# Split softmax pieces and staged transposes of the probabilities for the first and last tile, and per-bank release of the score banks

A Trainium2 kernel in raw Bass, reviewed for correctness before it was run.

## The reference

~~~python
import numpy as np
import jax
import jax.numpy as jnp
def _softmax(x, axis=-1):
    return jax.nn.softmax(x, axis=axis)
def _gelu(x):
    return jax.nn.gelu(x, approximate=True)
def _silu(x):
    return jax.nn.silu(x)
def _sigmoid(x):
    return jax.nn.sigmoid(x)
def _layernorm(x, axis=-1, eps=1e-05):
    m = jnp.mean(x, axis=axis, keepdims=True)
    v = jnp.var(x, axis=axis, keepdims=True)
    return (x - m) / jnp.sqrt(v + eps)
def _scatter_add(tgt, idx, src, axis=0):
    return tgt.at[idx].add(src)
def _segment_sum(src, seg, n):
    return jax.ops.segment_sum(src, seg, n)
kernel_name = 'mk_flamingo_gated_d1_seqx_r2_0164e8'
def setup_inputs(seed: int=0):
    np.random.seed(seed)
    _w = jnp.asarray
    def _rec_inputs():
        import jax
        import jax.numpy as jnp
        _rk = jax.random.key(seed)
        x = -0.0003929 + 0.9999 * jax.random.normal(jax.random.fold_in(_rk, 1), (4, 2048, 512), jnp.float32)
        _lenS = 2048 - jax.random.randint(jax.random.fold_in(_rk, 7), (4,), 0, max(1, 2048 // 4) + 1, jnp.int32)
        _lenS2 = 77 - jax.random.randint(jax.random.fold_in(_rk, 8), (4,), 0, max(1, 77 // 4) + 1, jnp.int32)
        _ctx_768P = jax.random.normal(jax.random.fold_in(_rk, 11), (4, 16, 384), jnp.float32)
        _ctx_768c = jax.random.dirichlet(jax.random.fold_in(_rk, 511), 0.3 * jnp.ones((16,), jnp.float32), (4, 77))
        _ctx_768t = jnp.einsum('bsk,bkd->bsd', _ctx_768c, _ctx_768P)
        _ctx_768t = _ctx_768t * jax.lax.rsqrt(jnp.mean(jnp.square(_ctx_768t)) + 1e-12) * 0.953939
        ctx_768 = 2.09791e-05 + 1.00001 * (_ctx_768t + 0.3 * jax.random.normal(jax.random.fold_in(_rk, 611), (4, 77, 384), jnp.float32))
        _g = jax.random.normal(jax.random.fold_in(_rk, 9001), (2, 1), jnp.float32)
        _g = jnp.sign(_g) * jnp.maximum(jnp.abs(_g), 1.0) + (_g == 0) * 1.0
        g_xattn = _g[0]
        g_ffn = _g[1]
        return (x, ctx_768, g_xattn, g_ffn)
    x, ctx_768, g_xattn, g_ffn = _rec_inputs()
    def _L0_xattn_setup():
        import jax, jax.numpy as jnp
        import numpy as np
        HEADS = 16
        DIM_HEAD = 64
        SCALE = DIM_HEAD ** (-0.5)
        key = jax.random.key(seed)
        ks = jax.random.split(key, 7)
        B, SQ, SKV, QD, CD, ID = (4, 2048, 512, 512, 384, HEADS * DIM_HEAD)
        s = lambda d: 1.0 / np.sqrt(d)
        return {'x': jax.random.normal(ks[0], (B, SQ, QD), jnp.float32), 'context': jax.random.normal(ks[1], (B, SKV, CD), jnp.float32), 'Wq': jax.random.normal(ks[2], (QD, ID), jnp.float32) * s(QD), 'Wk': jax.random.normal(ks[3], (CD, ID), jnp.float32) * s(CD), 'Wv': jax.random.normal(ks[4], (CD, ID), jnp.float32) * s(CD), 'Wo': jax.random.normal(ks[5], (ID, QD), jnp.float32) * s(ID), 'bo': jnp.zeros((QD,), jnp.float32)}
    _L0_xattn_all = _L0_xattn_setup()
    _L0_xattn_in = {k: v for k, v in _L0_xattn_all.items() if k in ('Wq', 'Wk', 'Wv', 'Wo', 'bo')}
    del _L0_xattn_all
    def _L0_ffn_setup():
        import jax, jax.numpy as jnp
        import numpy as np
        NUM_OPS, B, T, D = (8, 8, 256, 512)
        key = jax.random.key(seed)
        k1, k2, k3, k4 = jax.random.split(key, 4)
        x = jax.random.normal(k1, (B, T, D), dtype=jnp.float32)
        W = jax.random.normal(k2, (NUM_OPS, D, D), dtype=jnp.float32) * 0.02
        b = jnp.zeros((NUM_OPS, D), dtype=jnp.float32)
        logits = 0.001 * jax.random.normal(k3, (NUM_OPS,), dtype=jnp.float32)
        u = jax.random.uniform(k4, (NUM_OPS,), dtype=jnp.float32, minval=1e-06, maxval=1.0 - 1e-06)
        return {'x': x, 'W': W, 'b': b, 'logits': logits, 'u': u}
    _L0_ffn_all = _L0_ffn_setup()
    _L0_ffn_in = {k: v for k, v in _L0_ffn_all.items() if k in ('W', 'b', 'logits', 'u')}
    del _L0_ffn_all
    return {'x': x, 'ctx_768': ctx_768, 'g_xattn': g_xattn, 'g_ffn': g_ffn, 'L0_xattn_Wq': _L0_xattn_in['Wq'], 'L0_xattn_Wk': _L0_xattn_in['Wk'], 'L0_xattn_Wv': _L0_xattn_in['Wv'], 'L0_xattn_Wo': _L0_xattn_in['Wo'], 'L0_xattn_bo': _L0_xattn_in['bo'], 'L0_ffn_W': _L0_ffn_in['W'], 'L0_ffn_b': _L0_ffn_in['b'], 'L0_ffn_logits': _L0_ffn_in['logits'], 'L0_ffn_u': _L0_ffn_in['u']}
def reference(x, ctx_768, g_xattn, g_ffn, L0_xattn_Wq, L0_xattn_Wk, L0_xattn_Wv, L0_xattn_Wo, L0_xattn_bo, L0_ffn_W, L0_ffn_b, L0_ffn_logits, L0_ffn_u):
    import jax
    import jax.numpy as jnp
    def _L0_xattn_ref(x, context, Wq, Wk, Wv, Wo, bo):
        import jax, jax.numpy as jnp
        import numpy as np
        HEADS = 16
        DIM_HEAD = 64
        SCALE = DIM_HEAD ** (-0.5)
        b, sq, _ = x.shape
        def split_heads(t):
            return t.reshape(b, -1, HEADS, DIM_HEAD).transpose(0, 2, 1, 3)
        q = split_heads(x @ Wq)
        k = split_heads(context @ Wk)
        v = split_heads(context @ Wv)
        sim = jnp.einsum('bhid,bhjd->bhij', q, k) * SCALE
        attn = jax.nn.softmax(sim, axis=-1)
        out = jnp.einsum('bhij,bhjd->bhid', attn, v)
        out = out.transpose(0, 2, 1, 3).reshape(b, sq, HEADS * DIM_HEAD)
        return out @ Wo + bo
    def _L0_ffn_ref(x, W, b, logits, u):
        import jax, jax.numpy as jnp
        import numpy as np
        NUM_OPS, B, T, D = (8, 8, 256, 512)
        gumbel = -jnp.log(-jnp.log(u))
        idx = jnp.argmax(jax.nn.log_softmax(logits) + gumbel)
        out = jnp.einsum('btd,de->bte', x, W[idx]) + b[idx]
        return out
    x = x + jnp.tanh(g_xattn[0]) * _L0_xattn_ref(_layernorm(x, axis=-1), ctx_768, L0_xattn_Wq, L0_xattn_Wk, L0_xattn_Wv, L0_xattn_Wo, L0_xattn_bo)
    x = x + jnp.tanh(g_ffn[0]) * _L0_ffn_ref(_layernorm(x, axis=-1), L0_ffn_W, L0_ffn_b, L0_ffn_logits, L0_ffn_u)
    return x
_drawn_inputs = setup_inputs
def setup_inputs(seed=0):
    import zlib
    import numpy as np
    out = dict(_drawn_inputs(seed))
    spreads = {'L0_xattn_bo': (0.0, 0.1), 'L0_ffn_b': (0.0, 0.1)}
    factors = {}
    for name, (base, spread) in spreads.items():
        noise = np.random.default_rng([zlib.crc32(name.encode()), seed]).standard_normal(out[name].shape)
        drawn = base * np.exp(spread * noise) if base else spread * noise
        out[name] = jnp.asarray(drawn.astype(out[name].dtype))
    for name, factor in factors.items():
        out[name] = (out[name] * factor).astype(out[name].dtype)
    return out
~~~

## The kernel before

This version passed the check below.

Parts that the change does not touch are left out, as marked.

~~~python
from contextlib import ExitStack
import concourse.bass as bass
from concourse import mybir
ALU = mybir.AluOpType
ACT = mybir.ActivationFunctionType
AX = mybir.AxisListType
F32 = mybir.dt.float32
F16 = mybir.dt.float16
U32 = mybir.dt.uint32
P = 128
HEADS = 16
DH = 64
EPS = 1e-5
OPERAND_BITS = 10
FOLD_BITS = -13
XN_BITS = 8
PROB_BITS = 14
WF_BITS = 13
def flamingo_layer(nc, x, ctx_in, g_xattn, g_ffn, wq, wk, wv, wo, bo, ffn_w, ffn_b, logits, u, out):
    B, SQ, D = x.shape
    _, J, CD = ctx_in.shape
    ID = HEADS * DH
    HJ = HEADS * J
    NOPS = ffn_w.shape[0]
    KT = D // P
    CT = CD // P
    HP = ID // P
    BJ = B * J
    NQ = SQ // P
    NC = -(-HJ // P)
    BODY = (NC - 1) * P
    TAIL = HJ - BODY
    TH = TAIL // 2
    LOW = NC * P
    KEYS = 2 * NC * P
    assert TAIL % 2 == 0 and TAIL + TH <= P
    HB = 512 // J
    BANKS = [(h, min(h + HB, HEADS)) for h in range(0, HEADS, HB)]
    NT = B * NQ
    FIRST = 6
    LOOPS = (NT - 3 - FIRST) // B
    assert B == 4 and D == 512 and len(BANKS) == 3
    with ExitStack() as stack:
        def sb(name, shape, dt=F32):
            return stack.enter_context(nc.sbuf_tensor(name, shape, dt))
        def sem(name):
            return stack.enter_context(nc.semaphore(name))
        A_WORDS = KT * B * HJ
        VW_WORDS = KT * B * KEYS // 2
        SLOT_WORDS = B * KEYS // 2
        DIAG_WORDS = 2 * BJ * HP
        LOOP_WORDS = SLOT_WORDS + DIAG_WORDS + HP * D
# ... lines 53 to 62 left out
        class Carve:
            def __init__(self, base):
                self.base, self.at = base, 0
            def take(self, words):
                self.at += words
                return self.base[:, self.at - words:self.at]
        slots_at = A_WORDS - (KT - 1) * SLOT_WORDS
        slots = big[:, slots_at:A_WORDS + SLOT_WORDS].bitcast(F16).rearrange("p (t b n) -> p t b n", t=KT, b=B)
# ... lines 71 to 95 left out
        def blocks_of(words):
            return words.bitcast(F16).rearrange("p (s h b e n) -> p s h b e n", s=2, h=HP, b=B, e=2)
        v_diag = blocks_of(vw_arena[:, (KT - 1) * SLOT_WORDS:(KT - 1) * SLOT_WORDS + DIAG_WORDS])
        k_diag = blocks_of(arena[:, SLOT_WORDS:SLOT_WORDS + DIAG_WORDS])
# ... lines 100 to 112 left out
        probs = c.take(HJ)
        ps = c.take(KEYS // 2).bitcast(F16)
        pT = c.take(KEYS // 2).bitcast(F16).rearrange("p (c n) -> p c n", n=P)
        bias = c.take(2 * D).rearrange("p (k n) -> p k n", k=2)
        wf_split = c.take(KT * D).bitcast(F16).rearrange("p (s k n) -> p s k n", s=2, k=KT)
        assert c.at <= LOOP_WORDS, c.at
        amax, pow2, scl = cst[:, 0:8], cst[:, 8:16], cst[:, 16:24]
        WQ, VV, WO, KK, WF = range(5)
# ... lines 121 to 129 left out
        banks = stack.enter_context(nc.psum_tensor("banks", [P, 8, 512], F32))
        s_ps = banks[:, 0:3, :]
        o_ps, f_ps = banks[:, 3, :], banks[:, 4, :]
        ctx_loaded = sem("ctx_loaded")
        wv_loaded, wo_loaded, wq_loaded, wk_loaded = ([sem(f"{w}_loaded{n}") for n in range(2)] for w in ("wv", "wo", "wq", "wk"))
        wf_loaded, small_loaded, gates_loaded, bias_loaded = sem("wf_loaded"), sem("small_loaded"), sem("gates_loaded"), sem("bias_loaded")
        ident_zero, ident_ready, diag_zeroed, pads_set = sem("ident_zero"), sem("ident_ready"), sem("diag_zeroed"), sem("pads_set")
        ctxT_done, ctxT_copied = sem("ctxT_done"), sem("ctxT_copied")
        k_done, k_copied, v_done, v_copied = sem("k_done"), sem("k_copied"), sem("v_done"), sem("v_copied")
        amax_ready, amax_shared, pow2_ready, scale_ready = sem("amax_ready"), sem("amax_shared"), sem("pow2_ready"), sem("scale_ready")
        wqT_done, wqT_hi, wqT_lo = sem("wqT_done"), sem("wqT_hi"), sem("wqT_lo")
        k_hi, k_lo, v_hi, v_lo = sem("k_hi"), sem("k_lo"), sem("v_hi"), sem("v_lo")
        wo_hi, wo_scaled_ready, wo_lo, wf_hi, wf_lo = sem("wo_hi"), sem("wo_scaled_ready"), sem("wo_lo"), sem("wf_hi"), sem("wf_lo")
        k_scaled_ready, wo_part, wq_part, wf_part, v_part, k_part = sem("k_scaled_ready"), sem("wo_part"), sem("wq_part"), sem("wf_part"), sem("v_part"), sem("k_part")
        a_done, a_hi, a_lo = sem("a_done"), sem("a_hi"), sem("a_lo")
        vwT_done, vwT_hi, vwT_tail, vwT_lo = sem("vwT_done"), sem("vwT_hi"), sem("vwT_tail"), sem("vwT_lo")
        vw_turned, vw_turned_end = [sem(f"vw_turned{t}") for t in range(KT)], sem("vw_turned_end")
        pick_step, idx_ready, gate_ready = sem("pick_step"), sem("idx_ready"), sem("gate_ready")
        exp_scale_ready, o_scale_ready, f_scale_ready, bias_ready = (
            sem("exp_scale_ready"), sem("o_scale_ready"), sem("f_scale_ready"), sem("bias_ready"))
        consts_set = sem("consts_set")
        x_loaded, x_first = [sem(f"x_loaded{r}") for r in range(2)], sem("x_first")
        turn_due = sem("turn_due")
        out_stored = [sem(f"out_stored{r}") for r in range(2)]
        x_stats, x_var, ve1_ready, x_rstd, xn_ready, res_ready = (
            sem("x_stats"), sem("x_var"), sem("ve1_ready"), sem("x_rstd"), sem("xn_ready"), sem("res_ready"))
        x_hi, x_lo, xT_turned = sem("x_hi"), sem("x_lo"), sem("xT_turned")
        s_done, mx_ready, shifted, exp_done = sem("s_done"), sem("mx_ready"), sem("shifted"), sem("exp_done")
        sum_ready, rsum_ready, p_ready, p_hi, p_lo, pT_turned, pad_zeroed = (
            sem("sum_ready"), sem("rsum_ready"), sem("p_ready"), sem("p_hi"), sem("p_lo"), sem("pT_turned"), sem("pad_zeroed"))
        p_tail = sem("p_tail")
        o_done, x2_ready, x2_stats, x2_var, ve2_ready, x2_rstd, x2n_ready, x2b_ready = (
            sem("o_done"), sem("x2_ready"), sem("x2_stats"), sem("x2_var"), sem("ve2_ready"), sem("x2_rstd"), sem("x2n_ready"), sem("x2b_ready"))
        x2_hi, x2_lo, x2T_turned, f_done, out_ready = (
            sem("x2_hi"), sem("x2_lo"), sem("x2T_turned"), sem("f_done"), sem("out_ready"))
        block = stack.enter_context(nc.Block())
        def tile(q, b, lag):
            return q + (b + lag) // B, (b + lag) % B
        def valid(q):
            return not isinstance(q, int) or 0 <= q < NQ
        def nth(q, b, per=1):
            return q * (B * per) + b * per
        def positive(q, b, back):
            return not isinstance(q, int) or q * B + b - back >= 0
        def pieces(q, b):
            alone = isinstance(q, int) and q * B + b in (0, NT - 1)
            return [(k, k + 1) for k in range(len(BANKS))] if alone else [(0, len(BANKS))]
        def pieces_done(q, b, piece):
            first = isinstance(q, int) and (q, b) == (0, 0)
            return nth(q, b) + (0 if first else len(BANKS) - 1) + pieces(q, b).index(piece) + 1
        def heads_of(piece):
            return BANKS[piece[0]][0], BANKS[piece[1] - 1][1]
        def last_ffn(q, b):
            return isinstance(q, int) and q * B + b == NT - 1
        def steps(eng, step):
            for n in range(FIRST):
                step(*tile(0, 0, n))
            with eng.Fori(FIRST // B, FIRST // B + LOOPS) as q:
                for n in range(B):
                    step(*tile(q, FIRST % B, n))
            for n in range(FIRST + LOOPS * B, NT + 3):
                step(*tile(0, 0, n))
        PW = 2 * J
        def half_pair(u):
            return banks[:, u % 8, :].rearrange("p (b n) -> p b n", b=2)[:, :, 0:PW]
        def pair_banks(h):
            return banks[:, 2 * h % 8:2 * h % 8 + 2, :].rearrange("p g (b n) -> p (g b) n", b=2)[:, :, 0:PW]
        def half_blocks(diag, s, h, g):
            return diag[:, s, h, 2 * g:2 * g + 2, :, :].rearrange("p b e n -> p (b e n)")
        def low_pieces(h):
            for start, stop, to in ((0, BODY, LOW), (BODY, BODY + TH, TAIL), (BODY + TH, HJ, LOW + TAIL - TH)):
                lo, hi = max(start, h * PW), min(stop, (h + 1) * PW)
                if lo < hi:
                    yield lo - h * PW, hi - h * PW, lo + to
        LOWS = [sum(len(list(low_pieces(g))) for g in range(h)) for h in range(HP + 1)]
        def slot(t, cols):
            return slots[:, bass.ds(t, 1), :, cols].rearrange("p o b n -> p (o b) n")
        def low(lo, value, scale, hi):
            return nc.vector.scalar_tensor_tensor(out=lo, in0=value, scalar=scale, in1=hi, op0=ALU.mult, op1=ALU.subtract)
        def one_head(diag, rows, s, e):
            return diag[rows, s, :, :, e, :].rearrange("p h b n -> p (h b) n")
        def by_batch(data, rows):
            return data[rows, :, :].rearrange("p h (b n) -> p (h b) n", b=B)
        @block.sync
        def _(sp):
# ... lines 215 to 233 left out
            sp.dma_start(wf_raw, ffn_w[bass.ds(op, 1), :, :].rearrange("o (k p) n -> p (o k) n", p=P)).then_inc(wf_loaded, 16)
            def due(semaphore, count):
                sp.wait_ge(semaphore, count)
                sp.sem_inc(turn_due, 1)
            def turn_x(q1, b1):
                due(x_lo, nth(q1, b1) + 1)
                if positive(q1, b1, 1):
                    due(s_done, nth(q1, b1, len(BANKS)))
                sp.dma_start_transpose(xT.rearrange("p s k n -> p (s k) n"),
                                       xs.rearrange("p s n -> p (s n)")).then_inc(xT_turned, 16)
# ... lines 244 to 250 left out
            for t in range(KT):
# ... lines 252 to 258 left out
                for b in range(B):
# ... lines 260 to 263 left out
                    sp.dma_start_transpose(vw[:, t, b, :, :], slots[:, t, b, :]).then_inc(
                        vw_turned_end if t == KT - 1 and b >= 2 else vw_turned[t], 16)
            sp.wait_ge(a_done, KT * HP)
            sp.dma_start(bias[:, 0, :], bo.rearrange("(a n) -> a n", a=1).to_broadcast([P, D])).then_inc(bias_loaded, 16)
            sp.dma_start(bias[:, 1, :], ffn_b[bass.ds(op, 1), :].to_broadcast([P, D])).then_inc(bias_loaded, 16)
            for t in range(KT):
                sp.wait_ge(vw_turned[t], 16 * (B if t < KT - 1 else 2))
            sp.wait_ge(vw_turned_end, 16 * 2)
            def step(q, b):
                q1, b1 = tile(q, b, 1)
                q2, b2 = tile(q, b, -2)
                q3, b3 = tile(q, b, -3)
                ql, bl = tile(q, b, 3)
                def store():
                    sp.wait_ge(out_ready, nth(q3, b3) + 1)
                    sp.dma_start(out[b3, bass.ds(q3 * P, P), :], outb[:, b3 % 2, :]).then_inc(out_stored[b3 % 2], 16)
                if valid(q3) and valid(q):
                    store()
                if valid(q2):
                    if positive(q2, b2, 1) and not last_ffn(q2, b2):
                        due(f_done, nth(q2, b2))
                    due(x2_lo, nth(q2, b2) + 1)
                    turned = xT if last_ffn(q2, b2) else x2T
                    sp.dma_start_transpose(turned.rearrange("p s k n -> p (s k) n"),
                                           x2s.rearrange("p s n -> p (s n)")).then_inc(x2T_turned, 16)
                if valid(q3) and not valid(q):
                    store()
                if valid(q1):
                    turn_x(q1, b1)
                if isinstance(q, int) and (q, b) == (0, 0):
                    load_x(0, 2)
                if valid(ql):
                    load_x(ql, bl)
                if valid(q):
                    if positive(q, b, 1):
                        due(o_done, nth(q, b))
                    else:
                        sp.wait_ge(pad_zeroed, 1)
                    due(p_tail, nth(q, b) + 1)
                    due(p_lo, pieces_done(q, b, pieces(q, b)[-1]))
                    sp.dma_start_transpose(pT, ps).then_inc(pT_turned, 16)
            steps(sp, step)
            for r in range(2):
                sp.wait_ge(out_stored[r], 16 * (NT // 2))
        @block.gpsimd
        def _(pool):
            nc.gpsimd.memset(ident[:, :], 0.0).then_inc(ident_zero, 1)
            pool.wait_ge(ident_zero, 1)
            nc.gpsimd.affine_select(out=ident[:, :], in_=ident[:, :], compare_op=ALU.not_equal, fill=1.0, base=0,
                                    pattern=[[-1, P]], channel_multiplier=1).then_inc(ident_ready, 1)
            pool.dma_start(gate_in[:, 0:1], g_xattn.rearrange("(a n) -> a n", a=1).to_broadcast([P, 1])).then_inc(gates_loaded, 16)
            pool.dma_start(gate_in[:, 1:2], g_ffn.rearrange("(a n) -> a n", a=1).to_broadcast([P, 1])).then_inc(gates_loaded, 16)
            nc.gpsimd.memset(neg_half, -0.5).then_inc(consts_set, 1)
            nc.gpsimd.memset(eps, EPS).then_inc(consts_set, 1)
            pool.wait_ge(consts_set, 2)
            def x_scale(q1, b1):
                pool.wait_ge(x_var, nth(q1, b1) + 1)
                nc.gpsimd.tensor_tensor(ve1, mv1[:, 1:2], eps, ALU.add).then_inc(ve1_ready, 1)
                pool.wait_ge(ve1_ready, nth(q1, b1) + 1)
                nc.gpsimd.tensor_tensor(rstd1, ve1, neg_half, ALU.pow).then_inc(x_rstd, 1)
            nc.gpsimd.memset(v_diag.rearrange("p s h b e n -> p (s h b e n)").bitcast(U32), 0).then_inc(diag_zeroed, 1)
            x_scale(0, 0)
            nc.gpsimd.memset(k_diag.rearrange("p s h b e n -> p (s h b e n)").bitcast(U32), 0).then_inc(diag_zeroed, 1)
            def share(k):
                pool.wait_ge(amax_ready, k + 1)
                nc.gpsimd.partition_all_reduce(amax_all[:, k:k + 1], amax[:, k:k + 1], P,
                                               bass.bass_isa.ReduceOp.max).then_inc(amax_shared, 1)
            def output_low(t):
                cols = slice(t * P, (t + 1) * P)
# ... lines 333 to 348 left out
            pool.wait_ge(xT_turned, 16)
            nc.gpsimd.memset(slots.rearrange("p t b (s n) -> p (t b s) n", s=2)[:, :, BODY + TAIL + TH:LOW], 0.0).then_inc(pads_set, 1)
            for t in range(KT // 2, KT):
                output_low(t)
# ... lines 353 to 356 left out
            for e in range(2):
                rows = slice(DH * e, DH * e + DH)
                pool.wait_ge(*((wo_lo, KT) if e == 0 else (k_lo, e)))
                pool.wait_ge(k_hi, 4 * e + 4)
                nc.gpsimd.tensor_tensor(one_head(k_diag, rows, 1, e), by_batch(k_scaled, rows), one_head(k_diag, rows, 0, e),
                                        ALU.subtract).then_inc(k_lo, 1)
            def residual(q1, b1):
                if positive(q1, b1, 4):
                    pool.wait_ge(out_ready, nth(q1, b1) - 3)
                nc.gpsimd.tensor_tensor(res[:, b1, :], xin[:, b1 % 2, :], bias[:, 0, :], ALU.add).then_inc(res_ready, 1)
            pool.wait_ge(k_lo, 2)
            x_scale(0, 1)
            pool.wait_ge(a_done, KT * HP)
            nc.gpsimd.memset(ps.rearrange("p (s n) -> p s n", s=2)[:, :, BODY + TAIL + TH:LOW], 0.0).then_inc(pad_zeroed, 1)
            pool.wait_ge(bias_loaded, 32)
            pool.wait_ge(gate_ready, 1)
# ... lines 373 to 377 left out
            def step(q, b):
# ... lines 379 to 385 left out
                if valid(q1):
                    if not isinstance(q, int) or nth(q1, b1) > 1:
                        x_scale(q1, b1)
                    residual(q1, b1)
                if isinstance(q, int) and (q, b) == (0, 0):
                    share(WF)
                if valid(q2):
# ... lines 393 to 396 left out
        def _(act):
# ... lines 398 to 409 left out
            def blocks_high(diag, data, k, e, h0, h1):
                rows = slice(DH * e, DH * e + DH)
                return nc.scalar.activation(diag[rows, 0, h0:h1, :, e, :].rearrange("p h b n -> p (h b) n"),
                                            data[rows, h0:h1, :].rearrange("p h (b n) -> p (h b) n", b=B),
                                            ACT.Copy, scale=scl[rows, k:k + 1])
            def x_high(q1, b1):
                act.wait_ge(xn_ready, nth(q1, b1) + 1)
                if positive(q1, b1, 1):
                    act.wait_ge(xT_turned, nth(q1, b1, 16))
                nc.scalar.activation(xs[:, 0, :], xn, ACT.Copy, scale=2.0 ** XN_BITS).then_inc(x_hi, 1)
# ... lines 420 to 450 left out
            def fold_v_high(t):
                for h in range(HP):
# ... lines 453 to 455 left out
                    n = (t * HP + h - 2) // 3
                    if n < 8 and (t * HP + h - 2) % 3 == 0:
                        if n == 0:
                            act.wait_ge(scale_ready, KK + 1)
                            act.wait_ge(diag_zeroed, 2)
                        blocks_high(k_diag, kT, KK, n // 4, n % 4 * 2, n % 4 * 2 + 2).then_inc(k_hi, 1)
                act.wait_ge(vwT_hi, t * HP + HP)
                nc.scalar.copy(slot(t, slice(LOW + BODY, LOW + BODY + TAIL)), slot(t, slice(BODY, HJ))).then_inc(vwT_tail, 1)
            for t in range(KT):
                if t == KT - 1:
                    act.wait_ge(xT_turned, 16)
                fold_v_high(t)
            act.wait_ge(gates_loaded, 32)
            nc.scalar.activation(gates, gate_in, ACT.Tanh).then_inc(gate_ready, 1)
            for k in range(KT):
                act.wait_ge(vw_turned[min(k, KT - 2)], 16 * B)
                for h in range(HP):
                    act.wait_ge(a_done, k * HP + h + 1)
                    nc.scalar.activation(a_split[:, k, 0, :, h * PW:(h + 1) * PW], pair_banks(h), ACT.Copy,
                                         scale=2.0 ** FOLD_BITS).then_inc(a_hi, 1)
            act.wait_ge(exp_scale_ready, 1)
            def step(q, b):
                q1, b1 = tile(q, b, 1)
                q2, b2 = tile(q, b, -2)
                if valid(q2):
                    act.wait_ge(x2n_ready, nth(q2, b2) + 1)
                    if positive(q2, b2, 1):
                        act.wait_ge(x2T_turned, nth(q2, b2, 16))
                    nc.scalar.activation(x2s[:, 0, :], x2n, ACT.Copy, scale=2.0 ** XN_BITS).then_inc(x2_hi, 1)
                first = isinstance(q, int) and (q, b) == (0, 0)
                if first:
                    x_high(q1, b1)
                if valid(q):
                    exponentials(q, b, 0)
                if valid(q1) and not first:
                    x_high(q1, b1)
                if valid(q):
                    exponentials(q, b, 1)
                    *early, last = pieces(q, b)
                    for piece in early[:1]:
                        probs_high(q, b, piece)
                    exponentials(q, b, 2)
                    for piece in early[1:] + [last]:
                        probs_high(q, b, piece)
                    act.wait_ge(p_hi, pieces_done(q, b, last))
                    nc.scalar.copy(ps.rearrange("p (s n) -> p s n", s=2)[:, :, HJ:HJ + TH],
                                   ps[:, BODY:HJ].rearrange("p (s n) -> p s n", s=2)).then_inc(p_tail, 1)
                    if isinstance(q, int) and (q, b) == (0, 1):
                        act.wait_ge(scale_ready, WF + 1)
                        nc.scalar.activation(wf_split[:, 0, :, :], wf_raw, ACT.Copy, scale=scl[:, WF:WF + 1]).then_inc(wf_hi, 1)
            NB = len(BANKS)
            def exponentials(q, b, k):
                cols = slice(BANKS[k][0] * J, BANKS[k][1] * J)
                act.wait_ge(shifted, nth(q, b, NB) + k + 1)
                nc.scalar.activation(probs[:, cols], probs[:, cols], ACT.Exp, scale=exp_scale).then_inc(exp_done, 1)
            def probs_high(q, b, piece):
                h0, h1 = heads_of(piece)
                act.wait_ge(p_ready, pieces_done(q, b, piece))
                if piece[0] == 0 and positive(q, b, 1):
                    act.wait_ge(pT_turned, nth(q, b, 16))
                elif piece[0] == 0:
                    act.wait_ge(pad_zeroed, 1)
                nc.scalar.activation(ps[:, h0 * J:h1 * J], probs[:, h0 * J:h1 * J], ACT.Copy,
                                     scale=2.0 ** PROB_BITS).then_inc(p_hi, 1)
            steps(act, step)
        @block.vector
        def _(dve):
            draw_logits, shifted_logits = pick[0:1, 0:8], pick[0:1, 16:24]
            dve.wait_ge(small_loaded, 32)
            nc.vector.reduce_max(pick[0:1, 34:35], draw_logits, AX.X).then_inc(pick_step, 1)
            dve.wait_ge(pick_step, 1)
            nc.vector.tensor_scalar(shifted_logits, draw_logits, pick[0:1, 34:35], None, ALU.subtract).then_inc(pick_step, 1)
            dve.wait_ge(pick_step, 6)
            nc.vector.tensor_scalar(pick[0:1, 56:64], shifted_logits, pick[0:1, 33:34], None, ALU.subtract).then_inc(pick_step, 1)
            dve.wait_ge(pick_step, 7)
            nc.vector.tensor_tensor(pick[0:1, 64:72], pick[0:1, 56:64], pick[0:1, 48:56], ALU.subtract).then_inc(pick_step, 1)
            dve.wait_ge(pick_step, 8)
            nc.vector.max(pick[0:1, 72:80], pick[0:1, 64:72]).then_inc(pick_step, 1)
            dve.wait_ge(pick_step, 9)
            nc.vector.max_index(pick_idx[0:1, :], pick[0:1, 72:80], pick[0:1, 64:72]).then_inc(idx_ready, 1)
            def power_of_two_scale(k, bits):
                dve.wait_ge(amax_shared, k + 1)
                nc.vector.tensor_scalar(amax[:, k:k + 1], amax_all[:, k:k + 1], 1e-30, None, ALU.max).then_inc(pow2_ready, 1)
                dve.wait_ge(pow2_ready, 3 * k + 1)
                nc.vector.tensor_scalar(pow2[:, k:k + 1].bitcast(U32), amax[:, k:k + 1].bitcast(U32), 0x7F800000, None,
                                        ALU.bitwise_and).then_inc(pow2_ready, 1)
                dve.wait_ge(pow2_ready, 3 * k + 2)
                nc.vector.tensor_scalar(pow2[:, k:k + 1], pow2[:, k:k + 1], 2.0 ** -bits, None, ALU.mult).then_inc(pow2_ready, 1)
                dve.wait_ge(pow2_ready, 3 * k + 3)
# ... lines 545 to 557 left out
            def x_moments(q1, b1):
                if positive(q1, b1, 1):
                    dve.wait_ge(x_loaded[b1 % 2], (q1 * 2 + b1 // 2 + 1) * 16)
                else:
                    dve.wait_ge(x_first, 16)
                nc.vector.bn_stats(bn1, xin[:, b1 % 2, :]).then_inc(x_stats, 1)
# ... lines 564 to 645 left out
            NB = len(BANKS)
            def by_head(ap):
                return ap.rearrange("p (h n) -> p h n", n=J)
            def step(q, b):
                q1, b1 = tile(q, b, 1)
# ... lines 651 to 653 left out
                def maxima(k):
                    h0, h1 = BANKS[k]
                    dve.wait_ge(s_done, nth(q, b, NB) + k + 1)
                    nc.vector.reduce_max(mx[:, h0:h1], by_head(s_ps[:, k, 0:(h1 - h0) * J]), AX.X).then_inc(mx_ready, 1)
                def shift(k):
                    h0, h1 = BANKS[k]
                    dve.wait_ge(mx_ready, nth(q, b, NB) + k + 1)
                    nc.vector.tensor_tensor(by_head(probs[:, h0 * J:h1 * J]), by_head(s_ps[:, k, 0:(h1 - h0) * J]),
                                            mx[:, h0:h1].unsqueeze(2).to_broadcast([P, h1 - h0, J]), ALU.subtract).then_inc(shifted, 1)
                def softmax(piece):
                    h0, h1 = heads_of(piece)
                    there = pieces_done(q, b, piece)
                    values, factors = by_head(probs[:, h0 * J:h1 * J]), rsum[:, h0:h1]
                    dve.wait_ge(exp_done, nth(q, b, NB) + piece[1])
                    nc.vector.reduce_sum(sums[:, h0:h1], values, AX.X).then_inc(sum_ready, 1)
                    dve.wait_ge(sum_ready, there)
                    nc.vector.reciprocal(factors, sums[:, h0:h1]).then_inc(rsum_ready, 1)
                    dve.wait_ge(rsum_ready, there)
                    nc.vector.tensor_tensor(values, values, factors.unsqueeze(2).to_broadcast([P, h1 - h0, J]),
                                            ALU.mult).then_inc(p_ready, 1)
                def probs_low(piece):
                    h0, h1 = heads_of(piece)
                    dve.wait_ge(p_hi, pieces_done(q, b, piece))
                    low(ps[:, LOW + h0 * J:LOW + h1 * J], probs[:, h0 * J:h1 * J], 2.0 ** PROB_BITS,
                        ps[:, h0 * J:h1 * J]).then_inc(p_lo, 1)
                def output():
                    if not positive(q3, b3, 1):
                        dve.wait_ge(f_scale_ready, 1)
                    dve.wait_ge(f_done, nth(q3, b3) + 1)
                    dve.wait_ge(x2b_ready, nth(q3, b3) + 1)
                    if positive(q3, b3, 2):
                        dve.wait_ge(out_stored[b3 % 2], (q3 * 2 + b3 // 2) * 16)
                    nc.vector.scalar_tensor_tensor(out=outb[:, b3 % 2, :], in0=f_ps, scalar=f_scale, in1=res[:, b3, :],
                                                   op0=ALU.mult, op1=ALU.add).then_inc(out_ready, 1)
                if valid(q2):
                    dve.wait_ge(x2_stats, nth(q2, b2) + 1)
                if valid(q3) and valid(q):
                    output()
                first = isinstance(q, int) and (q, b) == (0, 0)
                second = isinstance(q, int) and (q, b) == (0, 1)
                if valid(q1):
                    x_moments(q1, b1)
                if valid(q2):
                    nc.vector.bn_aggr(mv2, bn2).then_inc(x2_var, 1)
                if valid(q1):
                    dve.wait_ge(x_stats, nth(q1, b1) + 1)
                if valid(q) and not first:
                    maxima(0)
                if valid(q1):
                    x_variance()
                if first:
                    matrix_part(0)
                    x_normalized(q1, b1)
                    matrix_part(1)
                    x_low(q1, b1)
                    maxima(0)
                if valid(q):
                    shift(0)
                if valid(q2):
                    dve.wait_ge(x2_rstd, nth(q2, b2) + 1)
                    nc.vector.tensor_scalar(x2n, res[:, b2, :], mv2[:, 0:1], rstd2, ALU.subtract, ALU.mult).then_inc(x2n_ready, 1)
                if valid(q):
                    maxima(1)
                if valid(q1) and not first:
                    x_normalized(q1, b1)
                if valid(q):
                    shift(1)
                    *early, last = pieces(q, b)
                    for piece in early[:1]:
                        softmax(piece)
                if valid(q2):
                    dve.wait_ge(x2_hi, nth(q2, b2) + 1)
                    low(x2s[:, 1, :], x2n, 2.0 ** XN_BITS, x2s[:, 0, :]).then_inc(x2_lo, 1)
                def attention_sum():
                    dve.wait_ge(o_done, nth(qp, bp) + 1)
                    dve.wait_ge(res_ready, nth(qp, bp) + 1)
                    if not positive(qp, bp, 1):
                        dve.wait_ge(o_scale_ready, 2)
                    nc.vector.scalar_tensor_tensor(out=res[:, bp, :], in0=o_ps, scalar=o_scale, in1=res[:, bp, :],
                                                   op0=ALU.mult, op1=ALU.add).then_inc(x2_ready, 1)
                    dve.wait_ge(x2_ready, nth(qp, bp) + 1)
                    nc.vector.bn_stats(bn2, res[:, bp, :]).then_inc(x2_stats, 1)
                if valid(q):
                    maxima(2)
                    shift(2)
                if valid(q1) and not first:
                    x_low(q1, b1)
                if valid(q):
                    for piece in early[1:] + [last]:
                        softmax(piece)
                    if second:
                        loop_scales()
                    if not early:
                        attention_sum()
                    for piece in early + [last]:
                        probs_low(piece)
                    if first:
                        matrix_part(2)
                        matrix_part(3)
                        largest_part(WF, wf_max, wf_part)
                    if second:
                        matrix_low()
                if valid(q3) and not valid(q):
                    output()
                if valid(qp) and not (valid(q) and not early):
                    attention_sum()
            steps(dve, step)
        @block.tensor
        def _(pe):
            def split_products(ps, lhs, rhs, first, last):
                for n, (l, r) in enumerate(((0, 0), (0, 1), (1, 0))):
                    mm = nc.tensor.matmul(ps, lhs(l), rhs(r), start=first and n == 0, stop=last and n == 2)
                return mm
            pe.wait_ge(ident_ready, 1)
            pe.wait_ge(ctx_loaded, 16)
            for b in range(B):
                for k in range(CT):
                    mm = nc.tensor.transpose(banks[:, b, k * J:(k + 1) * J], ctx_raw[:, b, k * P:(k + 1) * P], ident[0:J, 0:J])
                mm.then_inc(ctxT_done, 1)
            pe.wait_ge(ctxT_copied, B)
            for h in range(HP):
                if h % (HP // 2) == 0:
                    pe.wait_ge(wv_loaded[h // (HP // 2)], 16)
# ... lines 777 to 802 left out
                                            lambda s: half_blocks(blocks, s, h, g), True, True)
                    mm.then_inc(done, 1)
            def fold_v(t):
                def freed(h):
                    if h >= 4:
                        pe.wait_ge(vwT_lo, t * LOWS[HP] + LOWS[h - 3])
                    elif not isinstance(t, int):
                        pe.wait_ge(vwT_lo, t * LOWS[HP] + (LOWS[h + 5] - LOWS[HP]))
                pe.wait_ge(wo_lo, t + 1)
                fold(t, wo_split, v_diag, freed, vwT_done)
            fold_v(0)
            with pe.Fori(1, KT) as t:
                fold_v(t)
            pe.wait_ge(k_lo, 2)
            def fold_k(k):
                def freed(h):
                    if h >= 4:
                        pe.wait_ge(a_lo, k * HP + (h - 3))
                    elif not isinstance(k, int):
                        pe.wait_ge(a_lo, k * HP + (h + 5 - HP))
                    else:
                        pe.wait_ge(vwT_lo, (KT - 1) * LOWS[HP] + LOWS[h + 5])
                fold(k, wqT, k_diag, freed, a_done)
            fold_k(0)
            with pe.Fori(1, KT) as k:
                fold_k(k)
            def scores(q, b):
                pe.wait_ge(xT_turned, nth(q, b, 16) + 16)
                if positive(q, b, 1):
                    pe.wait_ge(shifted, nth(q, b, len(BANKS)))
                for n, (h0, h1) in enumerate(BANKS):
                    if not positive(q, b, 1):
                        pe.wait_ge(a_lo, (KT - 1) * HP + max(-(-h1 // 2), HP // 2 + n // 2 + 1))
                    for k in range(KT):
                        mm = split_products(s_ps[:, n, 0:(h1 - h0) * J], lambda s: xT[:, s, k, :],
                                            lambda s: a_split[:, k, s, b, h0 * J:h1 * J], k == 0, k == KT - 1)
                    mm.then_inc(s_done, 1)
            def attention(q, b):
                pe.wait_ge(pT_turned, nth(q, b, 16) + 16)
                if positive(q, b, 1):
                    pe.wait_ge(x2_ready, nth(q, b))
                else:
                    pe.wait_ge(a_lo, KT * HP)
                    for t in range(KT):
                        pe.wait_ge(vw_turned[t], 16 * (B if t < KT - 1 else 2))
                    pe.wait_ge(vw_turned_end, 16 * 2)
                for ch in range(NC - 1):
                    split_products(o_ps, lambda s: pT[:, s * NC + ch, :], lambda s: vw[:, :, b, s * NC + ch, :], ch == 0, False)
                for ch in (NC - 1, 2 * NC - 1):
                    mm = nc.tensor.matmul(o_ps, pT[0:TAIL + TH, ch, :], vw[0:TAIL + TH, :, b, ch, :],
                                          start=False, stop=ch == 2 * NC - 1)
                mm.then_inc(o_done, 1)
            def ffn(q, b):
                pe.wait_ge(x2T_turned, nth(q, b, 16) + 16)
                if positive(q, b, 1):
                    pe.wait_ge(out_ready, nth(q, b))
                else:
                    pe.wait_ge(wf_lo, 1)
                turned = xT if last_ffn(q, b) else x2T
                if last_ffn(*tile(q, b, 1)):
                    pe.wait_ge(x2n_ready, nth(q, b) + 2)
                for k in range(KT):
                    mm = split_products(f_ps, lambda s: turned[:, s, k, :], lambda s: wf_split[:, s, k, :], k == 0, k == KT - 1)
                mm.then_inc(f_done, 1)
            def step(q, b):
                qp, bp = tile(q, b, -1)
                q2, b2 = tile(q, b, -2)
                if valid(q):
                    scores(q, b)
                if valid(qp):
                    attention(qp, bp)
                if valid(q2):
                    ffn(q2, b2)
            steps(pe, step)
_INS = ["x", "ctx_768", "g_xattn", "g_ffn", "L0_xattn_Wq", "L0_xattn_Wk", "L0_xattn_Wv", "L0_xattn_Wo", "L0_xattn_bo",
        "L0_ffn_W", "L0_ffn_b", "L0_ffn_logits", "L0_ffn_u"]
def kernel(**inputs):
# ... lines 880 to 885 left out
    for name in _INS:
        a = np.ascontiguousarray(inputs[name])
        arrays[f"in_{name}"] = a
        args.append(nc.dram_tensor(f"in_{name}", a.shape, mb.dt.from_np(a.dtype), kind="ExternalInput").ap())
    shape = inputs["x"].shape
    args.append(nc.dram_tensor("out_0", shape, mb.dt.float32, kind="ExternalOutput").ap())
    flamingo_layer(nc, *args)
    r = run_bass_kernel_spmd(nc, [arrays], core_ids=[0])
    return r.results[0]["out_0"]
~~~

## The change

The first and last tiles have no neighbour to hide behind, so their probabilities are handled in two pieces: the first two score banks, then the third. SP transposes the seven whole chunks covered by the first piece as soon as their high and low halves exist, and PE starts the attention product on them while the rest is prepared. For later tiles PE refills each score bank as soon as that bank has been shifted, instead of waiting for all three.

~~~diff
--- before.py
+++ after.py
@@ -156,9 +156,9 @@
         x_hi, x_lo, xT_turned = sem("x_hi"), sem("x_lo"), sem("xT_turned")
         s_done, mx_ready, shifted, exp_done = sem("s_done"), sem("mx_ready"), sem("shifted"), sem("exp_done")
         sum_ready, rsum_ready, p_ready, p_hi, p_lo, pT_turned, pad_zeroed = (
             sem("sum_ready"), sem("rsum_ready"), sem("p_ready"), sem("p_hi"), sem("p_lo"), sem("pT_turned"), sem("pad_zeroed"))
-        p_tail = sem("p_tail")
+        p_tail, pT_parts = sem("p_tail"), sem("pT_parts")
         o_done, x2_ready, x2_stats, x2_var, ve2_ready, x2_rstd, x2n_ready, x2b_ready = (
             sem("o_done"), sem("x2_ready"), sem("x2_stats"), sem("x2_var"), sem("ve2_ready"), sem("x2_rstd"), sem("x2n_ready"), sem("x2b_ready"))
         x2_hi, x2_lo, x2T_turned, f_done, out_ready = (
             sem("x2_hi"), sem("x2_lo"), sem("x2T_turned"), sem("f_done"), sem("out_ready"))
@@ -172,12 +172,13 @@
         def positive(q, b, back):
             return not isinstance(q, int) or q * B + b - back >= 0
         def pieces(q, b):
             alone = isinstance(q, int) and q * B + b in (0, NT - 1)
-            return [(k, k + 1) for k in range(len(BANKS))] if alone else [(0, len(BANKS))]
+            return [(0, 2), (2, 3)] if alone else [(0, 3)]
+        EARLY = BANKS[1][1] * J // P
         def pieces_done(q, b, piece):
             first = isinstance(q, int) and (q, b) == (0, 0)
-            return nth(q, b) + (0 if first else len(BANKS) - 1) + pieces(q, b).index(piece) + 1
+            return nth(q, b) + (0 if first else 1) + pieces(q, b).index(piece) + 1
         def heads_of(piece):
             return BANKS[piece[0]][0], BANKS[piece[1] - 1][1]
         def last_ffn(q, b):
             return isinstance(q, int) and q * B + b == NT - 1
@@ -298,11 +299,20 @@
                     if positive(q, b, 1):
                         due(o_done, nth(q, b))
                     else:
                         sp.wait_ge(pad_zeroed, 1)
+                    *early, last = pieces(q, b)
+                    for piece in early:
+                        for s, half_ready in enumerate((p_hi, p_lo)):
+                            due(half_ready, pieces_done(q, b, piece))
+                            sp.dma_start_transpose(pT[:, s * NC:s * NC + EARLY, :],
+                                                   ps[:, s * LOW:s * LOW + EARLY * P]).then_inc(pT_parts, 16)
                     due(p_tail, nth(q, b) + 1)
-                    due(p_lo, pieces_done(q, b, pieces(q, b)[-1]))
-                    sp.dma_start_transpose(pT, ps).then_inc(pT_turned, 16)
+                    if early:
+                        sp.dma_start_transpose(pT[:, EARLY:NC, :], ps[:, EARLY * P:LOW]).then_inc(pT_parts, 16)
+                    due(p_lo, pieces_done(q, b, last))
+                    start = NC + EARLY if early else 0
+                    sp.dma_start_transpose(pT[:, start:, :], ps[:, start * P:]).then_inc(pT_turned, 16)
             steps(sp, step)
             for r in range(2):
                 sp.wait_ge(out_stored[r], 16 * (NT // 2))
         @block.gpsimd
@@ -490,13 +500,11 @@
                 if valid(q1) and not first:
                     x_high(q1, b1)
                 if valid(q):
                     exponentials(q, b, 1)
-                    *early, last = pieces(q, b)
-                    for piece in early[:1]:
-                        probs_high(q, b, piece)
                     exponentials(q, b, 2)
-                    for piece in early[1:] + [last]:
+                    *_, last = pieces(q, b)
+                    for piece in pieces(q, b):
                         probs_high(q, b, piece)
                     act.wait_ge(p_hi, pieces_done(q, b, last))
                     nc.scalar.copy(ps.rearrange("p (s n) -> p s n", s=2)[:, :, HJ:HJ + TH],
                                    ps[:, BODY:HJ].rearrange("p (s n) -> p s n", s=2)).then_inc(p_tail, 1)
@@ -512,8 +520,10 @@
                 h0, h1 = heads_of(piece)
                 act.wait_ge(p_ready, pieces_done(q, b, piece))
                 if piece[0] == 0 and positive(q, b, 1):
                     act.wait_ge(pT_turned, nth(q, b, 16))
+                    if isinstance(q, int) and (q, b) == (0, 1):
+                        act.wait_ge(pT_parts, 3 * 16)
                 elif piece[0] == 0:
                     act.wait_ge(pad_zeroed, 1)
                 nc.scalar.activation(ps[:, h0 * J:h1 * J], probs[:, h0 * J:h1 * J], ACT.Copy,
                                      scale=2.0 ** PROB_BITS).then_inc(p_hi, 1)
@@ -717,11 +727,8 @@
                 if valid(q1) and not first:
                     x_normalized(q1, b1)
                 if valid(q):
                     shift(1)
-                    *early, last = pieces(q, b)
-                    for piece in early[:1]:
-                        softmax(piece)
                 if valid(q2):
                     dve.wait_ge(x2_hi, nth(q2, b2) + 1)
                     low(x2s[:, 1, :], x2n, 2.0 ** XN_BITS, x2s[:, 0, :]).then_inc(x2_lo, 1)
                 def attention_sum():
@@ -738,15 +745,17 @@
                     shift(2)
                 if valid(q1) and not first:
                     x_low(q1, b1)
                 if valid(q):
-                    for piece in early[1:] + [last]:
+                    *early, last = pieces(q, b)
+                    for piece in early:
                         softmax(piece)
+                    softmax(last)
                     if second:
                         loop_scales()
                     if not early:
                         attention_sum()
-                    for piece in early + [last]:
+                    for piece in pieces(q, b):
                         probs_low(piece)
                     if first:
                         matrix_part(2)
                         matrix_part(3)
@@ -827,27 +836,34 @@
             with pe.Fori(1, KT) as k:
                 fold_k(k)
             def scores(q, b):
                 pe.wait_ge(xT_turned, nth(q, b, 16) + 16)
-                if positive(q, b, 1):
-                    pe.wait_ge(shifted, nth(q, b, len(BANKS)))
                 for n, (h0, h1) in enumerate(BANKS):
-                    if not positive(q, b, 1):
+                    if positive(q, b, 1):
+                        pe.wait_ge(shifted, nth(q, b, len(BANKS)) + n + 1 - len(BANKS))
+                    else:
                         pe.wait_ge(a_lo, (KT - 1) * HP + max(-(-h1 // 2), HP // 2 + n // 2 + 1))
                     for k in range(KT):
                         mm = split_products(s_ps[:, n, 0:(h1 - h0) * J], lambda s: xT[:, s, k, :],
                                             lambda s: a_split[:, k, s, b, h0 * J:h1 * J], k == 0, k == KT - 1)
                     mm.then_inc(s_done, 1)
             def attention(q, b):
-                pe.wait_ge(pT_turned, nth(q, b, 16) + 16)
+                *early, last = pieces(q, b)
+                if early:
+                    pe.wait_ge(pT_parts, 16 * (2 if nth(q, b) == 0 else 5))
+                else:
+                    pe.wait_ge(pT_turned, nth(q, b, 16) + 16)
                 if positive(q, b, 1):
                     pe.wait_ge(x2_ready, nth(q, b))
                 else:
                     pe.wait_ge(a_lo, KT * HP)
                     for t in range(KT):
                         pe.wait_ge(vw_turned[t], 16 * (B if t < KT - 1 else 2))
                     pe.wait_ge(vw_turned_end, 16 * 2)
                 for ch in range(NC - 1):
+                    if early and ch == EARLY:
+                        pe.wait_ge(pT_parts, 16 * (3 if nth(q, b) == 0 else 6))
+                        pe.wait_ge(pT_turned, nth(q, b, 16) + 16)
                     split_products(o_ps, lambda s: pT[:, s * NC + ch, :], lambda s: vw[:, :, b, s * NC + ch, :], ch == 0, False)
                 for ch in (NC - 1, 2 * NC - 1):
                     mm = nc.tensor.matmul(o_ps, pT[0:TAIL + TH, ch, :], vw[0:TAIL + TH, :, b, ch, :],
                                           start=False, stop=ch == 2 * NC - 1)
~~~

## The check

The check is the build for the chip, then a run in the instruction-level simulator with its race detector on. The run must end, and the outputs must be finite and agree with the reference within bounds. The ways it can end:

A. it passes
B. a data race: two accesses to the same memory (SBUF, PSUM or DRAM) that nothing orders, a PSUM bank conflict among them
C. a semaphore race: a wait that different increments can meet, or an increment or clear that is not ordered with a wait and can change what the wait sees
D. deadlock or hang: instructions wait on each other for ever, whether the build finds the cycle, the simulator stops, or the run times out
E. NaN or inf turns up in an output or on the way
F. wrong values: finite, but they differ from the reference by more than the check allows
G. a read of memory that was never written or still holds another tile's data, or an access out of bounds
H. the build refuses the kernel: no space, an operand or instruction that the hardware rules do not allow, or a check of the builder such as low-precision accumulation
I. the chip stops the program with an error

## The review, before the run

The shapes give J=77, HJ=1232, NC=10, BODY=1152, TAIL=80, TH=40, LOW=1280, NT=64 and EARLY=924//128=7.

**Piece counts.** `pieces_done` gives 1 and 2 for tile 0, 3 for tile 1, 64 for tile 62, and 65 and 66 for tile 63. Each of `sum_ready`, `rsum_ready`, `p_ready`, `p_hi` and `p_lo` rises once per piece, 66 in all. Safe.

**Transpose ranges.**
- The early pair reads `ps` 0:896 and 1280:2176. The first piece writes 0:924 and 1280:2204, which covers both.
- The third transpose reads 896:1280 after `p_tail`, which follows the last `p_hi`. The pad is covered by `pad_zeroed`.
- The fourth reads 2176:2560 into chunks 17 to 19 after the last `p_lo`.
- All 20 chunks are written once. Piece 2 writes from 924 and from 2204, outside the bytes the early pair reads. Safe.

**Reuse of `ps` and `pT`.**
- Tile 1's `probs_high` waits `pT_turned` 16 and `pT_parts` 48, which is all four transposes of tile 0.
- `pT` is rewritten only after `due(o_done, ...)`. Safe.

**Score banks.** `shifted` >= 3(n-1)+k+1 says that DVE has finished with bank k of tile n-1. `maxima(k)` precedes `shift(k)`, and all these increments come from DVE in order. PE then writes bank k while DVE reads other banks. `turn_x` still waits for all three `s_done`. Safe.

**Deadlock.**
- ACT now runs three exponentials, then the pieces. DVE runs three shifts, then the softmaxes, then the lows.
- In step 63, `attention_sum` for tile 62 follows `probs_low`. Of `x2_ready`, `attention(62)` needs only 62, and `attention(63)` comes a step later on PE. No cycle found.
- `early` is assigned before its use whenever `valid(q)` holds.

**Numerics.** The accumulation order over chunks is unchanged, with `start` only at ch 0. Safe.

**Least trusted: `pT_parts`.** Three DMAs of tile 0 increment it by 16 each: high early (D1), low early (D2) and high remainder (D3).
- PE waits `pe.wait_ge(pT_parts, 16 * (2 if nth(q, b) == 0 else 5))`, that is 32, and takes this to mean D1 and D2 have landed.
- SP does not wait for D2 before it issues D3. Between them stands only `due(p_tail, nth(q, b) + 1)`, an ACT event that says nothing of D2's completion.
- `p_tail` and the first `p_lo` both follow `softmax(last)` closely, so D2 and D3 will normally be in flight together.
- 32 can therefore be met by 16 from D1, 10 from D2 and 6 from D3, or by D1 and D3 whole. PE would then read `pT[:, NC + ch, :]` before D2 has filled it.
- Tile 63 repeats this: 48 is settled, then 80 is awaited while the sixth transpose may be counting.

Sharing the SP queue does not settle it. The Trainium skill's page "DMA: Bandwidth & Descriptors" says completion is not FIFO per issuing engine, and that two in-flight DMAs on one semaphore can satisfy a wait meant for the earlier one.

The visible older code avoids this pattern. It has one `vw_turned{t}` per t with a separate `vw_turned_end`, `out_stored` is split by parity, and `bias_loaded` is awaited only at its full total. `pT_turned` has one transfer in flight at a time, because ACT waits for it before rewriting `ps`. In the code shown, `pT_parts` is the first DMA semaphore awaited at a partial total while a further increment, issued with no wait for the counted ones, can be outstanding. A separate semaphore for D3 would close it.

The remaining doubt is whether the detector treats transposes issued from one queue as completing in order. If it does, nothing else here looks broken. It might also report the loss as a data race on `pT`.

A 29%, B 9%, C 54%, D 2%, E 1%, F 2%, G 1%, H 2%, I 0%.

Forecast: C

## The result

The version failed with a semaphore race.

~~~text
SemaphoreRace: PE (I-3235) waits for semaphore $192 pT_parts >= 32, which can be met by SP (I-139) (incremented it to 16), SP (I-142) (incremented it to 32) and also by SP (I-142) (incremented it to 32), SP (I-145) (incremented it to 48): on hardware the wait may pass after either.
~~~

## The repair

A later version passed the same check. Against the failing version:

~~~diff
--- before.py
+++ after.py
@@ -151,19 +151,19 @@
         x_loaded, x_first = [sem(f"x_loaded{r}") for r in range(2)], sem("x_first")
         turn_due = sem("turn_due")
         out_stored = [sem(f"out_stored{r}") for r in range(2)]
         x_stats, x_var, ve1_ready, x_rstd, xn_ready, res_ready = (
             sem("x_stats"), sem("x_var"), sem("ve1_ready"), sem("x_rstd"), sem("xn_ready"), sem("res_ready"))
         x_hi, x_lo, xT_turned = sem("x_hi"), sem("x_lo"), sem("xT_turned")
         s_done, mx_ready, shifted, exp_done = sem("s_done"), sem("mx_ready"), sem("shifted"), sem("exp_done")
         sum_ready, rsum_ready, p_ready, p_hi, p_lo, pT_turned, pad_zeroed = (
             sem("sum_ready"), sem("rsum_ready"), sem("p_ready"), sem("p_hi"), sem("p_lo"), sem("pT_turned"), sem("pad_zeroed"))
-        p_tail, pT_parts = sem("p_tail"), sem("pT_parts")
+        p_tail, pT_parts = sem("p_tail"), [sem(f"pT_part{i}") for i in range(3)]
         o_done, x2_ready, x2_stats, x2_var, ve2_ready, x2_rstd, x2n_ready, x2b_ready = (
             sem("o_done"), sem("x2_ready"), sem("x2_stats"), sem("x2_var"), sem("ve2_ready"), sem("x2_rstd"), sem("x2n_ready"), sem("x2b_ready"))
         x2_hi, x2_lo, x2T_turned, f_done, out_ready = (
             sem("x2_hi"), sem("x2_lo"), sem("x2T_turned"), sem("f_done"), sem("out_ready"))
         block = stack.enter_context(nc.Block())
         def tile(q, b, lag):
             return q + (b + lag) // B, (b + lag) % B
         def valid(q):
             return not isinstance(q, int) or 0 <= q < NQ
@@ -299,22 +299,22 @@
                     if positive(q, b, 1):
                         due(o_done, nth(q, b))
                     else:
                         sp.wait_ge(pad_zeroed, 1)
                     *early, last = pieces(q, b)
                     for piece in early:
                         for s, half_ready in enumerate((p_hi, p_lo)):
                             due(half_ready, pieces_done(q, b, piece))
                             sp.dma_start_transpose(pT[:, s * NC:s * NC + EARLY, :],
-                                                   ps[:, s * LOW:s * LOW + EARLY * P]).then_inc(pT_parts, 16)
+                                                   ps[:, s * LOW:s * LOW + EARLY * P]).then_inc(pT_parts[s], 16)
                     due(p_tail, nth(q, b) + 1)
                     if early:
-                        sp.dma_start_transpose(pT[:, EARLY:NC, :], ps[:, EARLY * P:LOW]).then_inc(pT_parts, 16)
+                        sp.dma_start_transpose(pT[:, EARLY:NC, :], ps[:, EARLY * P:LOW]).then_inc(pT_parts[2], 16)
                     due(p_lo, pieces_done(q, b, last))
                     start = NC + EARLY if early else 0
                     sp.dma_start_transpose(pT[:, start:, :], ps[:, start * P:]).then_inc(pT_turned, 16)
             steps(sp, step)
             for r in range(2):
                 sp.wait_ge(out_stored[r], 16 * (NT // 2))
         @block.gpsimd
         def _(pool):
             nc.gpsimd.memset(ident[:, :], 0.0).then_inc(ident_zero, 1)
@@ -516,19 +516,20 @@
                 cols = slice(BANKS[k][0] * J, BANKS[k][1] * J)
                 act.wait_ge(shifted, nth(q, b, NB) + k + 1)
                 nc.scalar.activation(probs[:, cols], probs[:, cols], ACT.Exp, scale=exp_scale).then_inc(exp_done, 1)
             def probs_high(q, b, piece):
                 h0, h1 = heads_of(piece)
                 act.wait_ge(p_ready, pieces_done(q, b, piece))
                 if piece[0] == 0 and positive(q, b, 1):
                     act.wait_ge(pT_turned, nth(q, b, 16))
                     if isinstance(q, int) and (q, b) == (0, 1):
-                        act.wait_ge(pT_parts, 3 * 16)
+                        for part_turned in pT_parts:
+                            act.wait_ge(part_turned, 16)
                 elif piece[0] == 0:
                     act.wait_ge(pad_zeroed, 1)
                 nc.scalar.activation(ps[:, h0 * J:h1 * J], probs[:, h0 * J:h1 * J], ACT.Copy,
                                      scale=2.0 ** PROB_BITS).then_inc(p_hi, 1)
             steps(act, step)
         @block.vector
         def _(dve):
             draw_logits, shifted_logits = pick[0:1, 0:8], pick[0:1, 16:24]
             dve.wait_ge(small_loaded, 32)
@@ -842,32 +843,34 @@
                         pe.wait_ge(shifted, nth(q, b, len(BANKS)) + n + 1 - len(BANKS))
                     else:
                         pe.wait_ge(a_lo, (KT - 1) * HP + max(-(-h1 // 2), HP // 2 + n // 2 + 1))
                     for k in range(KT):
                         mm = split_products(s_ps[:, n, 0:(h1 - h0) * J], lambda s: xT[:, s, k, :],
                                             lambda s: a_split[:, k, s, b, h0 * J:h1 * J], k == 0, k == KT - 1)
                     mm.then_inc(s_done, 1)
             def attention(q, b):
                 *early, last = pieces(q, b)
+                turns = 16 if not positive(q, b, 1) else 32
                 if early:
-                    pe.wait_ge(pT_parts, 16 * (2 if nth(q, b) == 0 else 5))
+                    for s in range(2):
+                        pe.wait_ge(pT_parts[s], turns)
                 else:
                     pe.wait_ge(pT_turned, nth(q, b, 16) + 16)
                 if positive(q, b, 1):
                     pe.wait_ge(x2_ready, nth(q, b))
                 else:
                     pe.wait_ge(a_lo, KT * HP)
                     for t in range(KT):
                         pe.wait_ge(vw_turned[t], 16 * (B if t < KT - 1 else 2))
                     pe.wait_ge(vw_turned_end, 16 * 2)
                 for ch in range(NC - 1):
                     if early and ch == EARLY:
-                        pe.wait_ge(pT_parts, 16 * (3 if nth(q, b) == 0 else 6))
+                        pe.wait_ge(pT_parts[2], turns)
                         pe.wait_ge(pT_turned, nth(q, b, 16) + 16)
                     split_products(o_ps, lambda s: pT[:, s * NC + ch, :], lambda s: vw[:, :, b, s * NC + ch, :], ch == 0, False)
                 for ch in (NC - 1, 2 * NC - 1):
                     mm = nc.tensor.matmul(o_ps, pT[0:TAIL + TH, ch, :], vw[0:TAIL + TH, :, b, ch, :],
                                           start=False, stop=ch == 2 * NC - 1)
                 mm.then_inc(o_done, 1)
             def ffn(q, b):
                 pe.wait_ge(x2T_turned, nth(q, b, 16) + 16)
                 if positive(q, b, 1):
~~~

## Why

Three transposes of one tile add 16 each to the single semaphore `pT_parts`, and PE waits for a count that any two of them can make.

For tile 0, `pieces` gives an early piece, so SP issues three transposes in turn:
- D1 is the high half of the early chunks, issued after `p_hi`.
- D2 is the low half, issued after `p_lo`.
- D3 is `sp.dma_start_transpose(pT[:, EARLY:NC, :], ps[:, EARLY * P:LOW]).then_inc(pT_parts, 16)`, issued after `due(p_tail, nth(q, b) + 1)`.

The message's numbers fit this. `due` is a wait and a `sem_inc`, so consecutive transposes lie three SP instructions apart: I-139, I-142, I-145. The values 16, 32 and 48 are the semaphore's first three increments, which are tile 0's.

PE's wait in `attention` is `pe.wait_ge(pT_parts, 16 * (2 if nth(q, b) == 0 else 5))`, which is 32 for tile 0. It is meant to say that D1 and D2 have landed. SP's waits before D2 and D3 are on events of DVE and ACT, and neither says that an earlier transpose has completed. All three can be outstanding together, so 32 may come from D1 and D2 or, as the tool says, from D2 and D3. If part of the 32 comes from D3's early engine completions, the matmuls on chunks 0 to 6 could read `pT` before D1 or D2 has filled it. Issue from one SP queue does not help: by the Trainium skill's "DMA: Bandwidth & Descriptors", completion is not FIFO per issuing engine.

Tile 63 has the same shape. The count stands at 48, the wait is for 80, and the three transposes would lift it to 96. The message does not mention that wait.

The waits for the full total were sound. ACT's `act.wait_ge(pT_parts, 3 * 16)` and PE's wait of 48 at `ch == EARLY` need all three increments. Tile 63's increments cannot reach them early, because `due(o_done, nth(q, b))` precedes its transposes.

The repair gives each transpose its own semaphore: `[sem(f"pT_part{i}") for i in range(3)]`. The lines that cure the fault are:
- the new `then_inc(pT_parts[s], 16)` and `then_inc(pT_parts[2], 16)`;
- PE's two waits `pe.wait_ge(pT_parts[s], turns)`.

Each semaphore now rises once for tile 0, to 16, and once for tile 63, to 32. `turns` is 16 for tile 0, since `positive(0, 0, 1)` is false, and 32 for tile 63. Each wait can therefore be met by only one set of transfers. This is a cure: PE now waits for the very transposes whose output it reads.

The new ACT loop and `pe.wait_ge(pT_parts[2], turns)` only carry the sound full-total waits over to the new semaphores. The repair has no unrelated lines. It leaves the piece split, the per-bank `shifted` waits and the reordered softmax alone, and that version passed, so those parts were not the fault.

A smaller change would keep D1 and D2 on one semaphore and move only D3 to another. The wait of 32 would then be a full total, as `gates_loaded` already is for two transfers. Not run.

The evidence does not settle whether the simulated run would have produced wrong numbers, or whether tile 63's wait would have been reported separately.

## On a chip

It could do harm: by the Trainium skill's "DMA: Bandwidth & Descriptors", a wait can pass early when two DMAs in flight share a semaphore, and this was seen on trn2 as stale data. Here PE could multiply stale chunks of `pT` and give wrong values with no error. No chip run of this kernel is shown, and how often PE arrives early enough is not known.

## The review in hindsight

The forecast was right, and the deciding step was to ask what stands between D2 and D3: "SP does not wait for D2 before it issues D3." Comparing the wait of 32 with a possible total of 48 then gave the fault, and the contrast with semaphores awaited only at their full total supported it.

There is one real flaw. The review's examples, "16 from D1, 10 from D2 and 6 from D3, or by D1 and D3 whole", both take D1 as landed. Nothing in SP's code orders D1's completion either, since only `due(half_ready, ...)` stands between D1 and D2. The tool's alternative is D2 with D3, with D1 missing. The letter is unaffected, but the set of chunks at risk includes the high half as well as the low.

The doubt about whether the detector takes same-queue transposes as completing in order is answered by the message: it does not.

## What to carry to other kernels

When one DMA is split into several that share a semaphore, compare each wait with the total that all transfers issued without an intervening completion wait could reach. If the wait is below that total, the count does not say which transfers have landed, even on one queue. Give each separately awaited transfer a semaphore that no other transfer in flight raises, or await only the full total. An event of another engine between two issues, such as `p_tail` here, does not order the completion of the first unless that event itself follows a wait for that completion.
